# A change to a kernel

A Trainium2 kernel in raw Bass. Each change is traced through the code before it is run; then its result is given, and at the end why.

## The inputs

From the reference program:

~~~python
kernel_name = 'mk_gnn_resnorm_d4_gnn_r8_8f13f9'
~~~

The reference program's inputs, by name, type and shape:

~~~text
x: float32 [1250, 512]
src: int32 [21250]
dst: int32 [21250]
edge_type_32: int32 [21250]
edge_type_8: int32 [21250]
edge_weight: float32 [21250]
edge_weight1: float32 [21250, 1]
node_vec1: float32 [1250, 1]
L0_gnn_basis0: float32 [4, 512, 512]
L0_gnn_comp0: float32 [8, 4]
L0_gnn_bias0: float32 [512]
L0_gnn_loop0: float32 [512, 512]
L0_gnn_basis1: float32 [4, 512, 512]
L0_gnn_comp1: float32 [8, 4]
L0_gnn_bias1: float32 [512]
L0_gnn_loop1: float32 [512, 512]
L1_gnn_bases: float32 [8, 512, 512]
L1_gnn_w_comp: float32 [32, 8]
L1_gnn_h_bias: float32 [512]
L2_gnn_W1: float32 [512, 512]
L2_gnn_b1: float32 [512]
L2_gnn_W2: float32 [512, 512]
L2_gnn_b2: float32 [512]
L3_gnn_f_w1: float32 [64, 16]
L3_gnn_f_b1: float32 [16]
L3_gnn_f_w2: float32 [16, 16]
L3_gnn_f_b2: float32 [16]
L3_gnn_s1_w: float32 [4, 16, 512]
L3_gnn_s1_b: float32 [4, 512]
L3_gnn_b1_w: float32 [4, 16, 512]
L3_gnn_b1_b: float32 [4, 512]
L3_gnn_wq: float32 [4, 512, 512]
L3_gnn_bq: float32 [4, 512]
L3_gnn_wk: float32 [4, 512, 512]
L3_gnn_bk: float32 [4, 512]
L3_gnn_wv: float32 [4, 512, 512]
L3_gnn_bv: float32 [4, 512]
L3_gnn_wo: float32 [4, 512, 512]
L3_gnn_bo: float32 [4, 512]
L3_gnn_s2_w: float32 [4, 16, 512]
L3_gnn_s2_b: float32 [4, 512]
L3_gnn_b2_w: float32 [4, 16, 512]
L3_gnn_b2_b: float32 [4, 512]
L3_gnn_m_w1: float32 [4, 512, 512]
L3_gnn_m_b1: float32 [4, 512]
L3_gnn_m_w2: float32 [4, 512, 512]
L3_gnn_m_b2: float32 [4, 512]
~~~

## The kernel

This version passes the check below. Parts that the changes do not touch are left out, as marked.

~~~python
from dataclasses import dataclass
import concourse.bass as bass
from concourse import mybir
F32R = mybir.dt.float32r
F32, I32, BF16, F16 = mybir.dt.float32, mybir.dt.int32, mybir.dt.bfloat16, mybir.dt.float16
ALU = mybir.AluOpType
ACT = mybir.ActivationFunctionType
AX = mybir.AxisListType
ds = bass.ds
DVE = mybir.EngineType.DVE
P = 128
N = 1250
NT = -(-N // P)
NP = NT * P
D = 512
KC = D // P
E = 21250
T = -(-E // (4 * P)) * 4
SLOTS = {"L0a": 8, "L0b": 12, "L1": 11}
PAD_DST = NP - 1
HEADS, BLOCKS = 4, 4
DH = D // HEADS
HALF = NT // 2
# ... lines 24 to 29 left out
SPANS = [(c, min(512, NP - c)) for c in range(0, NP, 512)]
GROUPS = -(-NT // 4)
PER_GROUP = 2
QUERY_GROUPS = NT // PER_GROUP
QUERIES = PER_GROUP * P
PARTS = [(m, n) for m in range(2) for n in range(len(SPANS))]
PIECES_BEFORE = {0: [(3, 5, NT)], 1: [(4, 0, 5)], 2: [(4, 5, NT)]}
# ... lines 37 to 42 stand in the diff
        self.shift, self.nodes, self.tiles = shift, 1 << shift, tiles
        self.unroll = unroll
        self.windows = NP >> shift
        self.groups = T // tiles
        self.steps = -(-(self.groups + self.windows - 1) // unroll) * unroll
        assert self.steps - self.groups <= self.windows
PATH0, PATH1, PATHC = Path(5, 16), Path(4, 13), Path(7, 4, 4)
# ... lines 50 to 55 left out
    def inc(self):
        self.n += 1
        self.semaphore.total += self.unit
        return self.semaphore.sem, self.unit
# ... lines 60 to 65 left out
        self.nc, self.at, self.n = nc, -(-nc.sbuf_base // 64) * 64, 0
# ... lines 67 to 77 left out
        at = self.at
        loaded = self.new(name, shape)
        self.at = at
# ... lines 81 to 86 left out
        self.M = Arena(nc)
        self.semaphores = {}
        self.bank = [nc.alloc_psum_tensor(f"bank{b}", [P, 512], F32) for b in range(8)]
# ... lines 90 to 96 left out
        return self.nc.dram_tensor(name, (NP, D), F32, kind="Internal").ap()
# ... lines 98 to 103 left out
def split_matmul(pe, acc, lhs, rhs, start, stop):
    pe.matmul(acc, lhs[0], rhs[0], start=start, stop=False)
    pe.matmul(acc, lhs[0], rhs[1], start=False, stop=False)
    return pe.matmul(acc, lhs[1], rhs[0], start=False, stop=stop)
def prepare(C):
    nc, A, M = C.nc, C.A, C.M
    pe, act, dve, pool, sp = C.engines
    bank = C.bank
    C.ident = M.new("ident", [P, P])
    C.ones = M.new("ones", [P, P])
    C.zero = M.new("zero", [P, 1])
    C.eps = M.new("eps", [P, 1])
    flag = M.new("unsorted", [1, 1], I32)
    C.stat = M.new("ln_stats", [P, HALF, 6])
    C.mv = M.new("ln_mean_var", [P, HALF, 2])
    C.rstd = M.new("ln_rstd", [P, HALF, 1])
    C.big = M.new("big", [P, 1])
    C.after_small = M.at
    C.window_of_step = {p: M.new("window_of_step", [1, p.steps], I32) for p in (PATH0, PATH1, PATHC)}
    C.after_constants = M.at
    C.iota = iota = M.new("iota", [P, 2 * P])
    C.src_i = {PATH1: M.new("src_index", [P, PATH1.steps], I32)}
    C.place = {PATH1: M.new("place_in_window", [P, PATH1.steps])}
    C.coef = {"L1": M.new("coef_L1", [P, 8, PATH1.steps])}
    C.after_layer1_edges = M.at
    C.src_i[PATH0] = M.new("src_index", [P, PATH0.steps], I32)
    C.place[PATH0] = M.new("place_in_window", [P, PATH0.steps])
    C.place[PATHC] = M.new("place_in_window", [P, PATHC.steps * PATHC.tiles])
    C.src_f = M.new("src_float", [P, PATHC.steps * PATHC.tiles])
    C.coef["L0a"] = M.new("coef_L0a", [P, 4, PATH0.steps])
    C.coef["L0b"] = M.new("coef_L0b", [P, 4, PATH0.steps])
    C.kindT = {p: M.new("types_by_step", [P, len(chunks(p.steps)), P], BF16) for p in (PATH0, PATH1)}
    C.weights = {p: M.new("weights", [P, p.steps]) for p in (PATH0, PATH1)}
    C.ident16 = M.new("ident_16bit", [P, P], BF16)
    C.onehot = M.new("relation_onehot", [P, 2, 4 * P])
    shared = C.landed("comp_in"), C.event("relations_numbered")
    of0 = Coefficients(C, PATH0, 8, [(C.coef["L0a"], "L0_gnn_comp0"), (C.coef["L0b"], "L0_gnn_comp1")], (4, 5), (6, 7), *shared)
    C.of_layer1 = Coefficients(C, PATH1, 32, [(C.coef["L1"], "L1_gnn_w_comp")], (4,), (5, 6), *shared)
    of0.begin()
    C.after_edges = M.at
    iota_i = M.new("iota_int", [P, 2 * P], I32)
    group_i = M.new("group_int", [P, 2], I32)
    group = M.new("group", [P, 2])
# ... lines 147 to 157 left out
    this, after = (M.new(n, [P, 2, P], I32) for n in ("dst_this", "dst_after"))
# ... lines 159 to 178 left out
        for path in (PATH0, PATHC):
# ... lines 180 to 186 left out
    def load_groups(lists, signal):
        for name in ("src", "dst"):
            sp.dma_start(grouped_i[name][0:PATHC.groups], lists[name][0:T * P].rearrange(
                "(t q e) -> t q e", e=P, q=PATHC.tiles)).then_inc(*signal.inc())
# ... lines 191 to 215 left out
    def on_dve_first():
        for p in (PATH0, PATHC):
            dve.memset(ends[p][:], 0).then_inc(*cleared.inc())
        dve.memset(C.ident[:], 0.0).then_inc(*made.inc())
# ... lines 220 to 226 left out
        dve.tensor_copy(group[:], group_i[:]).then_inc(*made.inc())
# ... lines 228 to 231 left out
        dve.tensor_copy(C.ident16[:], C.ident[:]).then_inc(*made.inc())
# ... lines 233 to 235 left out
        for c, rows in chunks(T):
# ... lines 237 to 239 left out
        for c, rows in chunks(T):
# ... lines 241 to 243 left out
        for c, rows in chunks(T):
# ... lines 245 to 250 left out
        for c, rows in chunks(T):
# ... lines 252 to 257 left out
    space = M.at
    M.at = C.after_edges
    C.G0 = M.new("G", [P, PATH0.windows + 1, D])
    C.after_G = M.at
    M.at += 4 * (SLOTS["L0a"] * D + SELECTORS * P + BATCH * PATH0.nodes)
    C.counting = CountBuffers(C)
    C.counting.clear_above(C, C.G0, C.after_edges, space, made(3))
    M.at = space
# ... lines 266 to 275 left out
    def mark_steps(p):
        for c, rows in chunks(p.groups):
# ... lines 278 to 281 left out
        for c, rows in chunks(p.groups):
            for to in (onehot16, onehot):
                if p in to:
                    dve.tensor_tensor(to[p][0:rows, c, :], hit[p][0:rows, c, 1, :], hit[p][0:rows, c, 0, :],
                                      ALU.subtract).then_inc(*hot.inc())
    def convert_edges(names):
# ... lines 288 to 294 left out
        for n in names:
            for c, rows in chunks(T):
                dve.tensor_tensor(parts16[n][0:rows, c, 1, :], whole[n][0:rows, c, :], parts16[n][0:rows, c, 0, :],
                                  ALU.subtract).then_inc(*converted.inc())
    def convert_kinds(p):
        for c, rows in chunks(T):
# ... lines 301 to 339 left out
        C.marked = {PATH0: hot.now()}
        convert_edges(("src", "dst"))
        convert_kinds(PATH0)
        C.converted = {PATH0: converted.now()}
# ... lines 344 to 347 left out
        C.marked[PATHC], C.converted[PATHC] = hot.now(), converted.now()
# ... lines 349 to 353 left out
        C.marked[PATH1], C.converted[PATH1] = hot.now(), converted.now()
# ... lines 355 to 366 left out
        for m, (c, rows, h) in enumerate(parts):
# ... lines 368 to 398 left out
    C.tables_made = taken.now()
    C.counting.clear_below(C, C.G0)
def sort_edges(C, load_edges):
    nc, A, M = C.nc, C.A, C.M
# ... lines 403 to 409 left out
    before = M.new("comes_before", [P, piece])
# ... lines 411 to 417 left out
    counting, placed = C.event("sort_counting"), C.event("sort_placed")
    numbered = C.event("sort_numbered")
    def on_sp():
        row = A["dst"][0:T * P].rearrange("(a n) -> a n", a=1)
        sp.dma_start(all_dst[:], broadcast(row, T * P)).then_inc(*staged_in.inc())
# ... lines 423 to 435 left out
    def on_dve():
# ... lines 437 to 441 left out
        for t in range(T):
# ... lines 443 to 452 left out
            dve.scalar_tensor_tensor(before[:, 0:P], all_f[:, at:at + P], dst[:, t:t + 1], lower[:], ALU.is_equal,
                                     ALU.mult).then_inc(*counting.inc())
# ... lines 455 to 478 left out
class Coefficients:
    def __init__(self, C, path, relations, tables, spread_banks, pick_banks, comp_in, numbered):
        M = C.M
        self.C, self.path, self.relations, self.tables = C, path, relations, tables
# ... lines 483 to 487 left out
        self.cols = self.per * self.nb
# ... lines 489 to 495 left out
        C = self.C
# ... lines 497 to 499 left out
        C, at = self.C, 0
# ... lines 501 to 513 left out
    def block(self):
        C, dve, per, nb = self.C, self.C.dve, self.per, self.nb
        dve.wait_ge(*self.comp_in.now())
        dve.wait_ge(*self.numbered.now())
        dve.scalar_tensor_tensor(
            self.blocks[:], C.iota[:, 0:per].rearrange("p (q b) -> p q b", b=1).to_broadcast([P, per, nb]),
            self.step[:, 0:1], self.comp[:].rearrange("p (q b) -> p q b", q=1).to_broadcast([P, per, nb]),
            ALU.is_equal, ALU.mult).then_inc(*self.numbered.inc())
        self.blocked = self.numbered.now()
    def lay_pickers(self, copy, signal):
        C, groups = self.C, P // self.per
# ... lines 525 to 532 left out
    def spread(self, k):
        C, pe = self.C, self.C.pe
# ... lines 535 to 538 left out
        to = C.bank[self.spread_banks[k % len(self.spread_banks)]]
# ... lines 540 to 545 left out
    def compare(self, k):
        C, dve = self.C, self.C.dve
        cols = len(self.batches[k]) * P
# ... lines 549 to 554 left out
        C, pe = self.C, self.C.pe
# ... lines 556 to 567 left out
    def weigh(self, k):
        C, dve, b = self.C, self.C.dve, self.complete(k)
        first = b * self.per_bank * self.per
# ... lines 571 to 573 left out
        at = 0
        for out, _ in self.tables:
            m = out.shape[1]
            dve.tensor_tensor(
                out[:, :, first:first + n].rearrange("p b s -> p s b"), got[:, :, at:at + m],
                C.weights[self.path][:, first:first + n].rearrange("p (s b) -> p s b", b=1).to_broadcast([P, n, m]),
                ALU.mult).then_inc(*self.weighed.inc())
# ... lines 581 to 598 left out
        k, at = divmod(s, self.PACE)
# ... lines 600 to 604 left out
        k, at = divmod(s, self.PACE)
# ... lines 606 to 609 left out
FIRST_STEPS, BIAS_ROWS = 2, 33
BATCH = 4
SELECTORS = 3 * BATCH
def aggregate(C, path, nb, co, rows, G, slots, ready, free=(), cleared=0, counting=None,
# ... lines 614 to 620 stand in the diff
    if counting:
        grid, same = C.iota[:, 0:path.nodes], M.new("same_node", [P, BATCH, path.nodes])
    else:
        grid = bank[3][:, 0:path.nodes]
        same = bank[3][:, P:P + BATCH * path.nodes].rearrange("p (t n) -> p t n", t=BATCH)
    gathered = [C.landed(f"gathered{u}") for u in range(slots)]
# ... lines 627 to 634 left out
    tiles = [divmod(n, KC) for n in range(NT * KC)]
# ... lines 636 to 640 left out
    def gather(s):
        pool.indirect_dma_start(xs[:, s % slots, :], None, rows, bass.IndirectOffsetOnAxis(
            ap=C.src_i[path][:, s:s + 1], axis=0)).then_inc(*gathered[s % slots].inc())
    def on_pool():
# ... lines 645 to 652 left out
        for s in range(slots, steps):
            pool.wait_ge(*multiplied(s - slots + 1))
# ... lines 655 to 676 left out
    def on_pe():
        for token in ready:
            pe.wait_ge(*token)
        for s in range(steps):
            pe.wait_ge(*gathered[s % slots](s // slots + 1))
            if s % BATCH == 0:
                pe.wait_ge(*selected(s // BATCH + 1))
            if s >= banks:
                pe.wait_ge(*added(s - banks + 1))
            pe.matmul(bank[s % banks][:], sel[:, s % SELECTORS, :], xs[:, s % slots, :], start=True,
                      stop=True).then_inc(*multiplied.inc())
            if counting:
                c, q = divmod(s, PATHC.tiles)
                if q == 0:
                    pe.wait_ge(*hot(c + 1))
# ... lines 692 to 698 stand in the diff
            elif turns_after(s) is not None:
                turn(turns_after(s))
            for work in beside:
                work.beside_on_pe(s)
        if counting:
            pe.wait_ge(*summed(len(SPANS) * PATHC.steps))
        for j in range(NT) if counting else late:
            turn(j)
    def sign(s):
# ... lines 708 to 714 stand in the diff
            act.wait_ge(*token)
        for work in beside:
            work.lay(act.copy, zeroed_act)
        if cleared < path.windows + 1:
            act.copy(G[:, cleared:, :], C.zero[:].rearrange("p (n d) -> p n d", n=1).to_broadcast(
                [P, path.windows + 1 - cleared, D])).then_inc(*zeroed_act.inc())
# ... lines 721 to 730 left out
    def select(i):
        first, n = i * BATCH, min(BATCH, steps - i * BATCH)
        if first >= SELECTORS:
            dve.wait_ge(*multiplied(first - SELECTORS + n))
# ... lines 735 to 742 left out
        at = first % SELECTORS
        dve.tensor_tensor(
# ... lines 745 to 747 left out
            ALU.mult).then_inc(*selected.inc())
    def windows_of(p, first, n):
        return nc.values_load_multi_w_load_instructions(
            C.window_of_step[p][0:1, first:first + n], engines=[DVE], min_val=0, max_val=p.windows,
            skip_runtime_bounds_check_because="a table that the chip has made of sorted nodes")[1]
    def count_one_hot(c):
        if c >= 2:
            dve.wait_ge(*counted(PATHC.tiles * (c - 1)))
        places = C.place[PATHC][:, c * PATHC.tiles:(c + 1) * PATHC.tiles]
        dve.tensor_tensor(
            counting.oh_dst[:, c % 2, :, :],
            C.iota[:, 0:P].rearrange("p (t n) -> p t n", t=1).to_broadcast([P, PATHC.tiles, P]),
# ... lines 760 to 766 stand in the diff
        to = counting.count[:, ds(w, 1), col:col + width].rearrange("p a n -> p (a n)")
        dve.tensor_tensor(to, to, bank[2 + 3 * (c % 2) + m][:, 0:width], ALU.add).then_inc(*summed.inc())
    def on_dve():
        for token in ready:
            dve.wait_ge(*token)
        if not counting:
            dve.tensor_copy(grid, C.iota[:, 0:path.nodes]).then_inc(*laid.inc())
            dve.wait_ge(*laid(1))
        select(0)
        select(1)
        if counting:
            count_one_hot(0)
        if counting:
# ... lines 780 to 809 stand in the diff
    on_act()
    on_pe()
    on_dve()
    M.at = space
    if counting:
        C.count_store = CountStore(C, counting, summed.now())
    over = [multiplied.now()] + ([counted.now()] if counting else [])
    return Turned([taken.now()], taken(HALF * KC), over)
# ... lines 818 to 822 left out
class OwnProduct:
    PACE, FIRST = 15, 4
    def __init__(self, C, end, x, hT, weight, bias, ready):
        self.C, self.end, self.x, self.hT, self.source, self.bias, self.ready = C, end, x, hT, weight, bias, ready
        self.loop_in = C.landed("weights_in")
        self.multiplied, self.added = C.event("product"), C.event("residual_added")
    def lay(self, copy, signal):
        C, sp = self.C, self.C.sp
# ... lines 831 to 836 left out
        sp.dma_start(self.bias_rows[:], broadcast(self.bias, D)).then_inc(*self.loop_in.inc())
    def beside_on_pe(self, s):
        C, pe = self.C, self.C.pe
# ... lines 840 to 854 left out
class CountStore:
    def __init__(self, C, counting, summed):
        self.C, self.count, self.summed = C, counting.count, summed
        self.stored = C.landed("count_stored")
    def row(self, j):
# ... lines 860 to 868 left out
class Norm:
    def __init__(self, C):
        self.C = C
        self.chain, self.measured = C.event("ln_chain"), C.event("ln_measured")
        self.rooted, self.normed = C.event("ln_rooted"), C.event("ln_normed")
    def moments(self, tiles):
        C, dve, chain, n = self.C, self.C.dve, self.chain, len(tiles)
        for j in range(n):
            dve.bn_stats(C.stat[:, j, :], tiles[j]).then_inc(*chain.inc())
# ... lines 878 to 882 left out
        C, dve, chain = self.C, self.C.dve, self.chain
# ... lines 884 to 887 left out
        C, dve = self.C, self.C.dve
# ... lines 889 to 891 left out
        C, act = self.C, self.C.act
        act.wait_ge(*self.measured(time))
        act.activation(C.rstd[:, 0:n, :], C.rstd[:, 0:n, :], ACT.Sqrt).then_inc(*self.rooted.inc())
    def norm(self, tiles, time, free=()):
        C, dve, n = self.C, self.C.dve, len(tiles)
# ... lines 897 to 899 left out
        for j in range(n):
            dve.tensor_scalar(tiles[j], tiles[j], C.mv[:, j, 0:1], C.rstd[:, j, :], ALU.subtract,
                              ALU.mult).then_inc(*self.normed.inc())
class TransposeX:
    def __init__(self, C, x, xT, at):
        self.C, self.x, self.xT, self.at = C, x, xT, at
# ... lines 906 to 908 left out
        C = self.C
        C.count_stored = C.count_store.stored.now()
# ... lines 911 to 913 left out
        C, pe = self.C, self.C.pe
# ... lines 915 to 923 left out
    def on_act(self):
        act = self.C.act
        for j in range(0, NT, 2):
            act.wait_ge(*self.turned(j + 1))
            act.copy(*self.moved(j)).then_inc(*self.by_act.inc())
        act.wait_ge(*self.by_dve(NT // 2))
    def on_dve(self):
        C, dve = self.C, self.C.dve
# ... lines 932 to 935 left out
class Hidden:
    def __init__(self, C, h, hT, rows):
        self.C, self.h, self.hT, self.rows = C, h, hT, rows
# ... lines 939 to 953 left out
        C, pe = self.C, self.C.pe
# ... lines 955 to 964 left out
    def on_act(self, half):
        C, act = self.C, self.C.act
        act.wait_ge(*self.summed(half + 1))
        for j in range(half * HALF, (half + 1) * HALF):
# ... lines 969 to 972 left out
            if j % 2 == 0:
                act.wait_ge(*self.turned(j + 1))
                act.copy(*self.moved(j)).then_inc(*self.by_act.inc())
# ... lines 976 to 987 left out
class ResidualNorm:
    def __init__(self, C, tile, rows, loads=None):
        self.C, self.tile, self.rows, self.loads = C, tile, rows, loads
# ... lines 991 to 1034 left out
        C, dve = self.C, self.C.dve
# ... lines 1036 to 1041 left out
    def on_dve(self, half):
        tiles = [self.tile(j) for j in range(half * HALF, (half + 1) * HALF)]
# ... lines 1044 to 1046 left out
def transform(C, products, bias, turned, ready, epilogue, extra=None, beside=0, other=None):
    M, bank = C.M, C.bank
# ... lines 1049 to 1056 left out
    steps = [(half, m, k) for half in range(2) for m in range(len(products)) for k in range(KC)]
# ... lines 1058 to 1152 left out
        for row in (0, last):
# ... lines 1154 to 1206 left out
        M = C.M
        self.sign_src = M.new("sign_src", [P, PATHC.tiles, NP], BF16)
        self.oh_dst = M.new("onehot_dst", [P, 2, PATHC.tiles, P], BF16)
        self.iota16 = M.new("node_iota_16bit", [P, NP], F16)
# ... lines 1211 to 1214 left out
        self.first = -(-max(used - place, 0) // (4 * D))
# ... lines 1216 to 1238 left out
    nc, A, M = C.nc, C.A, C.M
    pe, act, dve, pool, sp = C.engines
    hidden_rows, x1_rows = C.rows("hidden_rows"), C.rows("x1_rows")
    C.x1_rows = x1_rows
    C.count_rows = nc.dram_tensor("count_rows", (P, NT * NP), F32, kind="Internal").ap()
    G, after_G, counting = C.G0, C.after_G, C.counting
# ... lines 1245 to 1290 left out
class Conditioning:
# ... lines 1292 to 1351 left out
    def bias(self, m):
# ... lines 1353 to 1355 left out
        for n, (c, width) in enumerate(SPANS):
            ins = act.activation(to[0:COND, c:c + width], C.bank[5 + n][0:COND, 0:width], ACT.Identity,
                                 bias=self.fb[:, m:m + 1])
        ins.then_inc(*self.biased.inc())
    def on_act(self, o):
# ... lines 1361 to 1371 left out
        if o == 26:
            act.wait_ge(*self.stacked(2))
            act.copy(self.cond_hi[:], C.condT[:]).then_inc(*self.halved.inc())
    def on_dve(self, o):
        C, dve, chain, ang, turn, sig = self.C, self.C.dve, self.chain, self.ang, self.turn, self.sig
        magic = 1.5 * 2.0 ** 23
        if o == 4:
# ... lines 1379 to 1385 left out
            dve.tensor_scalar(self.kf[:], self.kf[:], 1.0 / 16, None, ALU.mult).then_inc(*chain.inc())
        if o == 5:
            dve.wait_ge(*self.cond_in(5))
            dve.wait_ge(*chain.now())
            dve.tensor_scalar(ang[:], ang[:], self.kf[:], self.quarter[:], ALU.mult, ALU.add).then_inc(*chain.inc())
# ... lines 1391 to 1393 left out
        if o == 7:
            dve.wait_ge(*chain.now())
            dve.tensor_scalar(turn[:], turn[:], magic, None, ALU.subtract).then_inc(*chain.inc())
        if o == 8:
            dve.wait_ge(*chain.now())
            dve.tensor_tensor(ang[:], ang[:], turn[:], ALU.subtract).then_inc(*self.angled.inc())
# ... lines 1400 to 1406 left out
        if o == 14 + NP // GATED:
            dve.wait_ge(*chain.now())
            dve.tensor_tensor(self.hid[:], self.hid[:], sig[:], ALU.mult).then_inc(*self.gated.inc())
        if o == 28:
            dve.wait_ge(*self.halved(1))
            mid = slice(STACK[1], STACK[2])
            dve.tensor_tensor(C.condR[mid, :], C.condT[mid, :], self.cond_hi[mid, :].bitcast(F32),
                              ALU.subtract).then_inc(*chain.inc())
            for rows in (slice(0, STACK[1]), slice(STACK[2], STACKED)):
                dve.tensor_copy(C.condR[rows, :], self.cond_hi[rows, :].bitcast(F32)).then_inc(*chain.inc())
def layer_2(C):
# ... lines 1418 to 1430 left out
    differed, degree = C.event("count_differences"), C.event("degree_chain")
# ... lines 1432 to 1463 left out
    def turn_row(j):
        pe.wait_ge(*differed(2 * (j + 1)))
        for n in range(GROUPS * j, GROUPS * (j + 1)):
            _, i0, many = groups[n]
# ... lines 1468 to 1489 left out
    def turned_to(n):
        j, i0, many = groups[n]
        return (count[:, i0:i0 + many, j * P:(j + 1) * P],
                bank[3 + n % 2][:, 0:many * P].rearrange("p (q n) -> p q n", n=P))
    def on_act():
        for token in C.layer1_done:
            act.wait_ge(*token)
        for i in range(NT + LAG):
            if i < NT:
# ... lines 1499 to 1501 left out
                act.copy(xT[:, i % 2], bank[5 + i % 2][:].rearrange("p (k n) -> p k n", k=KC)).then_inc(*xT_act.inc())
            if 1 <= i <= NT:
                act.wait_ge(*by_w2(i))
                act.copy(z[:, i - 1, :], bank[(7, 0)[(i - 1) % 2]][:]).then_inc(*z_taken.inc())
# ... lines 1506 to 1509 left out
                    if n % 2 == 0:
                        act.wait_ge(*turned(n + 1))
                        act.mul(*turned_to(n), 0.5).then_inc(*turned_act.inc())
# ... lines 1513 to 1523 stand in the diff
        dve.wait_ge(*added.now())
        dve.tensor_tensor(x[:, i, :], x[:, i, :], biases[:, 0, :], ALU.add).then_inc(*degree.inc())
    def on_dve():
        norm.on_dve(1)
        dve.wait_ge(*bias_in(2))
        dve.tensor_tensor(biases[:, 0, :], biases[:, 0, :], biases[:, 1, :], ALU.add).then_inc(*degree.inc())
        dve.wait_ge(*degree(1))
        for i in range(NT + LAG):
# ... lines 1532 to 1535 left out
            if i >= LAG:
                for n in range(GROUPS * (i - LAG), GROUPS * (i - LAG + 1)):
                    if n % 2:
                        dve.wait_ge(*turned(n + 1))
                        dve.tensor_scalar(*turned_to(n), 0.5, None, ALU.mult).then_inc(*turned_dve.inc())
        dve.wait_ge(*degree.now())
        dve.tensor_scalar(C.rdeg[:], C.rdeg[:], 0.5, 1.0, ALU.mult, ALU.max).then_inc(*degree.inc())
        dve.wait_ge(*degree.now())
        dve.reciprocal(C.rdeg[:], C.rdeg[:]).then_inc(*degree.inc())
# ... lines 1545 to 1549 left out
def layer_3(C):
# ... lines 1551 to 1556 left out
    slots = M.new("values_and_heads", [P, HEADS + 1, NP])
    attnT = slots[:, 0:HEADS, :]
    M.at = C.keep2 + 2 * 4 * KC * NP
    V_lo = M.new("value_parts_lo", [P, HEADS + 1, NP], F32R)
# ... lines 1561 to 1572 left out
    V_hi = M.new("value_parts_hi", [P, 2, NP], F32R)
# ... lines 1574 to 1578 left out
    over = M.new("inverse_sums", [P, QUERIES])
# ... lines 1580 to 1583 left out
    prob = M.new("prob", [P, 2, N])
    PT = M.new("probT", [P, 2, 2, NT, QUERIES], F32R)
# ... lines 1586 to 1632 left out
    spread = C.event("row_sums_spread")
    moved_lo = C.event("turned_by_dve")
    turned, moved, attended = C.event("prob_turned"), C.event("probT_moved"), C.event("attended")
    left = C.event("attnT_left")
# ... lines 1637 to 1646 left out
    HID = len(hidden_tiles)
    LAST = 2 * BLOCKS
    def split_weights(src, hi, lo, signal):
        pool.tensor_copy(hi, src).then_inc(*rounded.inc())
        pool.wait_ge(*rounded.now())
        pool.tensor_tensor(lo, src, hi.bitcast(F32), ALU.subtract).then_inc(*signal.inc())
    def clear_modulation(a):
        if a:
            pool.wait_ge(*modulation_split(a))
        if a % 2 == 0 and a:
            pool.wait_ge(*left(QUERY_GROUPS * HEADS * (a // 2)))
# ... lines 1658 to 1667 left out
    def split_modulation(a):
# ... lines 1669 to 1674 left out
        pool.tensor_tensor(modw[lowest], mod_raw[lowest], modw[lowest].bitcast(F32),
                           ALU.subtract).then_inc(*modulation_split.inc())
# ... lines 1677 to 1705 left out
    def root_tile(s, j):
        act.wait_ge(*measured(s * NT + j + 1))
        act.activation(rstds[:, j, :], means[:, j, 1:2], ACT.Sqrt, bias=C.eps[:]).then_inc(*rooted.inc())
    def norm_tile(s, j):
# ... lines 1710 to 1713 left out
        act.activation(xn[j % 2] if s < LAST else normed_x[:, j, :], x[:, j, :], ACT.Identity,
                       bias=shifts[:, j, :], scale=rstds[:, j, :]).then_inc(*normed.inc())
    def round_tile(s, j):
        act.wait_ge(*y_turned(s * NT + j + 1))
        act.copy(yT_new[0][:, :, j * P:(j + 1) * P], turned_tile(j)).then_inc(*y_hi.inc())
# ... lines 1719 to 1722 left out
    def shift_tile(s, j):
# ... lines 1724 to 1726 left out
        dve.scalar_tensor_tensor(shifts[:, j, :], means[:, j, 0:1], -1.0, rstds[:, j, :], ALU.mult,
                                 ALU.mult).then_inc(*shifted.inc())
    def modulate(s, j):
# ... lines 1730 to 1734 left out
        dve.scalar_tensor_tensor(y[:, r, :], bank[2 + 2 * r][:], 1.0, xn[r], ALU.add, ALU.mult).then_inc(*modulated.inc())
        dve.wait_ge(*modulated.now())
        dve.tensor_tensor(y[:, r, :], y[:, r, :], bank[3 + 2 * r][:], ALU.add).then_inc(*modulated.inc())
    def low_tile(s, j):
        cols = slice(j * P, (j + 1) * P)
        dve.wait_ge(*y_hi(s * NT + j + 1))
        dve.tensor_tensor(yT_new[1][:, :, cols], turned_tile(j), yT_new[0][:, :, cols].bitcast(F32),
                          ALU.subtract).then_inc(*y_lo.inc())
# ... lines 1743 to 1746 left out
    def mask_on_act(j):
        if 1 <= j <= NT:
# ... lines 1749 to 1752 left out
            act.activation(missing_columns(b), count_columns(b), ACT.Relu, bias=C.big[:], scale=-NEG).then_inc(*unseen.inc())
# ... lines 1754 to 1756 left out
    def mask_on_dve(j):
# ... lines 1758 to 1761 left out
        if FIRST_MERGE <= j < NT + FIRST_MERGE:
            b = j - FIRST_MERGE
            dve.wait_ge(*logged(b + 1))
            dve.scalar_tensor_tensor(count_columns(b), count_columns(b), DH ** 0.5, missing_columns(b), ALU.mult,
                                     ALU.subtract).then_inc(*mask_made.inc())
    def join_first():
# ... lines 1768 to 1783 left out
        def on_act():
            for j in range(NT + 1):
                if j < NT:
                    act.wait_ge(*measured2(j + 1))
                    act.activation(rstds2[:, j, :], means2[:, j, 1:2], ACT.Sqrt, bias=C.eps[:]).then_inc(*rooted2.inc())
# ... lines 1789 to 1803 left out
        def on_dve():
            for j in range(NT + 1):
# ... lines 1806 to 1818 left out
                if j < NT:
# ... lines 1820 to 1822 left out
                    dve.scalar_tensor_tensor(shifts2[:, j, :], means2[:, j, 0:1], -1.0, rstds2[:, j, :], ALU.mult,
                                             ALU.mult).then_inc(*shifted2.inc())
# ... lines 1825 to 1840 left out
    def join(s):
        i, p = (s - 1) // 2, (s - 1) * NT
        def on_pe():
            if s < LAST:
                pe.wait_ge(*modulation_split(s + 1))
            for j in range(NT):
                if j >= ahead(s):
                    multiply_tile(s, j)
                if s < LAST:
# ... lines 1850 to 1852 left out
                    if j == 2 and s % 2:
                        pe.wait_ge(*left(QUERY_GROUPS * HEADS * (i + 1)))
# ... lines 1855 to 1867 left out
        def on_pool():
            for j in range(NT):
                pool.wait_ge(*lhs_hi(p + j + 1))
                pool.tensor_tensor(lhs_parts[:, j % 2, 1], attnT[:, :, j * P:(j + 1) * P],
                                   lhs_parts[:, j % 2, 0].bitcast(F32), ALU.subtract).then_inc(*lhs_lo.inc())
# ... lines 1873 to 1908 left out
    def part_lhs(s, j):
# ... lines 1910 to 1912 left out
        if s % 2:
            act.wait_ge(*left(QUERY_GROUPS * (HEADS * (i + 1) - 1) + j // PER_GROUP + 1))
        else:
            act.wait_ge(*relued(HID * i + KC * (j // 4 + 1)))
        act.copy(lhs_parts[:, j % 2, 0], attnT[:, :, j * P:(j + 1) * P]).then_inc(*lhs_hi.inc())
# ... lines 1918 to 1975 left out
        on_pool()
        on_pe()
        on_dve()
        on_sp()
# ... lines 1980 to 1997 stand in the diff
    def project_first(i):
        first = 6 * i * HEADS
        def on_pe():
            pe.wait_ge(*queries_keys_split(i * HEADS + 1))
            for u, (m, n) in enumerate(PARTS):
                if u < 2:
                    pe.wait_ge(*values_projected(NT * i + NT - 1 + u))
                if m:
                    pe.wait_ge(*qk_lo(first + u - 3 + 1))
# ... lines 2007 to 2018 left out
    def attention(i):
        def scores(h, t):
# ... lines 2021 to 2024 left out
            for n, (c, width) in enumerate(SEEN):
                if t == 0:
                    pe.wait_ge(*qk_hi(6 * head + len(SPANS) + n + 1))
                    pe.wait_ge(*qk_lo(6 * head + len(SPANS) + n + 1))
                ins = split_matmul(pe, bank[n][:, 0:width], [qk[0, part][:, t * P:(t + 1) * P] for part in range(2)],
                                   [qk[1, part][:, c:c + width] for part in range(2)], True, True)
            ins.then_inc(*scored.inc())
        def turn(h, t):
            g = (i * HEADS + h) * NT + t
            pe.wait_ge(*exped(g + 1))
# ... lines 2035 to 2049 stand in the diff
                pe.wait_ge(*value_parts(head + 1))
                if G >= 2:
                    pe.wait_ge(*left(G - 1))
# ... lines 2053 to 2060 stand in the diff
                    ins = pe.transpose(acc[:, QUERIES + t * P:QUERIES + (t + 1) * P],
                                       rsum[:, h % 2, first + t:first + t + 1].to_broadcast([P, P]), C.ident[:])
                ins.then_inc(*attended.inc())
        def on_pe():
            for h in range(HEADS):
# ... lines 2066 to 2087 left out
                else:
                    multiply_tile(2 * i + 1, 0)
                    turn(h, NT - 1)
                    values_of(h, 3, 5, NT)
                    multiply_tile(2 * i + 1, 1)
# ... lines 2093 to 2100 stand in the diff
            head = i * HEADS + h
            G, at = head * QUERY_GROUPS + t // PER_GROUP, t % PER_GROUP
            act.wait_ge(*turned(head * NT + t + 1))
            if h == 0 and t == PER_GROUP:
# ... lines 2105 to 2110 left out
        def move_lo(h, t):
# ... lines 2112 to 2114 left out
            for of, (hi, lo) in moves(h, t):
                ins = dve.tensor_tensor(lo, of, hi.bitcast(F32), ALU.subtract)
            ins.then_inc(*moved_lo.inc())
        def spread_sums(h, group):
            G = (i * HEADS + h) * QUERY_GROUPS + group
# ... lines 2120 to 2126 stand in the diff
            act.wait_ge(*modulation_split(2 * i + 2))
            for h in range(HEADS):
                head = i * HEADS + h
                for t in range(NT):
                    for before, group in leaving(t):
                        if h >= before:
                            spread_sums(h - before, group)
# ... lines 2134 to 2147 left out
                else:
                    move(h, NT - 1)
                    for group in (3, 4):
                        spread_sums(h, group)
# ... lines 2152 to 2154 left out
            dve.wait_ge(*exped(g + 1))
            dve.tensor_scalar(r, r, 0.5, None, ALU.max).then_inc(*normalizing.inc())
            dve.wait_ge(*normalizing.now())
            dve.reciprocal(r, r).then_inc(*inverted.inc())
# ... lines 2159 to 2166 stand in the diff
                dve.wait_ge(*mask_made(NT))
            for h in range(HEADS):
                head = i * HEADS + h
                for t in range(NT):
                    g, s = head * NT + t, t % 2
                    for before, group in leaving(t):
                        if h >= before:
                            leave(h - before, group)
# ... lines 2175 to 2185 left out
                    dve.tensor_scalar(nmax[:, s:s + 1], rmax[:, s:s + 1], -0.1 * NEG, -scale, ALU.max,
                                      ALU.mult).then_inc(*shift.inc())
# ... lines 2188 to 2237 left out
    def multiply_hidden(i):
        s = 2 * i + 1
        g = s * NT
        first = HID * i
# ... lines 2242 to 2248 stand in the diff
                    pe.wait_ge(*relued(first + u - 4 + 1))
                for k in range(KC):
                    cols = slice(o * P, (o + 1) * P)
                    ins = split_matmul(pe, bank[u % 4][:, 0:width], [inner_hi[:, k, cols], inner_lo[:, k, cols]],
                                       [part[:, k, c:c + width] for part in yT_new], k == 0, k == KC - 1)
                ins.then_inc(*hidden.inc())
                if u < 2:
                    turn_tile(s, NT - 2 + u)
        def on_act():
# ... lines 2258 to 2264 stand in the diff
                if u == 2 * KC - 1:
                    part_lhs(s + 1, 0)
                    part_lhs(s + 1, 1)
        def on_dve():
# ... lines 2269 to 2351 left out
def kernel(**inputs):
# ... lines 2353 to 2372 left out
    A = {n: nc.dram_tensor(f"in_{n}", a.shape, mybir.dt.from_np(a.dtype), kind="ExternalInput").ap()
# ... lines 2374 to 2378 left out
~~~

## The check

Each version is built for the chip and then run in the instruction-level simulator with its race detector on. The run must end, and the outputs must be finite and agree with the reference within bounds. A version can fail by a data race, a semaphore race, a deadlock, NaN or inf, wrong values, a read of memory that it has not written, or a refusal by the build. The simulator fills memory that was never written with NaN and refuses most reads of bytes that still belong to an earlier tile.

## Change 1, to the kernel above

~~~diff
--- before.py
+++ after.py
@@ -37,6 +37,7 @@
 PIECES = {3: [(0, 0, 5)], 4: [(0, 5, NT)], 5: [(1, 0, 5)], 6: [(1, 5, NT)], 7: [(2, 0, 5)], 8: [(2, 5, NT)],
           9: [(3, 0, 5)]}
 SEEN = [(c, min(512, N - c)) for c in range(0, N, 512)]
+SIGNS = [(c, min(512, N + 1 - c)) for c in range(0, N + 1, 512)]
 EDGE_INPUTS = ("src", "dst", "edge_type_8", "edge_type_32", "edge_weight", "edge_weight1")
 class Path:
     def __init__(self, shift, unroll, tiles=1):
@@ -614,7 +615,7 @@
               beside=()):
     nc, M, bank = C.nc, C.M, C.bank
     pe, act, dve, pool, sp = C.engines
-    space, steps, U = M.at, path.steps, path.unroll
+    space, steps = M.at, path.steps
     banks = 2 if counting else 3
     xs = M.new("gathered", [P, slots, D])
     sel = M.new("selector", [P, SELECTORS, P])
@@ -692,7 +693,7 @@
                     if c >= 2:
                         pe.wait_ge(*summed(len(SPANS) * (c - 1)))
                 pe.wait_ge(*signed(s + 1))
-                for m, (col, width) in enumerate(SPANS):
+                for m, (col, width) in enumerate(SIGNS):
                     ins = pe.matmul(bank[2 + 3 * (c % 2) + m][:, 0:width], counting.oh_dst[:, c % 2, q, :],
                                     counting.sign_src[:, q, col:col + width], start=q == 0, stop=q == PATHC.tiles - 1)
                 ins.then_inc(*counted.inc())
@@ -708,7 +709,7 @@
         q = s % PATHC.tiles
         if s >= PATHC.tiles:
             act.wait_ge(*counted(s - PATHC.tiles + 1))
-        act.activation(counting.sign_src[:, q, :], counting.iota16[:], ACT.Sign, bias=C.src_f[:, s:s + 1],
+        act.activation(counting.sign_src[:, q, 0:N + 1], counting.iota16[:, 0:N + 1], ACT.Sign, bias=C.src_f[:, s:s + 1],
                        scale=-1.0).then_inc(*signed.inc())
     def on_act():
         for token in ready:
@@ -760,7 +761,7 @@
             places.rearrange("p (t n) -> p t n", n=1).to_broadcast([P, PATHC.tiles, P]),
             ALU.is_equal).then_inc(*hot.inc())
     def count_add(c, m, w):
-        col, width = SPANS[m]
+        col, width = SIGNS[m]
         dve.wait_ge(*counted((c + 1) * PATHC.tiles))
         if c and m == 0:
             dve.wait_ge(*summed(len(SPANS) * c))
@@ -780,30 +781,30 @@
             dve.wait_ge(*counting.cleared)
         if free:
             dve.wait_ge(*zeroed_pool(1))
+        count_windows = []
         for s in range(steps):
             if s == cleared < path.windows + 1:
                 dve.wait_ge(*zeroed_act(1))
-            if s % U == 0:
-                windows = windows_of(path, s, U)
+            if s % BATCH == 0:
+                windows = windows_of(path, s, min(BATCH, steps - s))
                 if counting:
-                    count_windows = windows_of(PATHC, s // PATHC.tiles, U // PATHC.tiles)
-            if s % BATCH == 0:
+                    count_windows.append(windows_of(PATHC, s // PATHC.tiles, 1)[0])
                 if s // BATCH + 2 < batches:
                     select(s // BATCH + 2)
-                if counting and s // PATHC.tiles + 1 < PATHC.steps:
-                    count_one_hot(s // PATHC.tiles + 1)
+            if counting and s % PATHC.tiles == 2 and s // PATHC.tiles + 1 < PATHC.steps:
+                count_one_hot(s // PATHC.tiles + 1)
             dve.wait_ge(*multiplied(s + 1))
             if s:
                 dve.wait_ge(*added(s))
-            g = G[:, ds(windows[s % U], 1), :].rearrange("p w d -> p (w d)")
+            g = G[:, ds(windows[s % BATCH], 1), :].rearrange("p w d -> p (w d)")
             dve.tensor_tensor(g, g, bank[s % banks][:], ALU.add).then_inc(*added.inc())
             if counting:
                 c, m = divmod(s, PATHC.tiles)
-                if c % PATHC.unroll and m < len(SPANS):
-                    count_add(c - 1, m, count_windows[(c - 1) % PATHC.unroll])
-                if s % U == U - 1:
+                if c and m:
+                    count_add(c - 1, m - 1, count_windows[c - 1])
+                if s == steps - 1:
                     for m in range(len(SPANS)):
-                        count_add(c, m, count_windows[c % PATHC.unroll])
+                        count_add(c, m, count_windows[c])
             for work in beside:
                 work.beside_on_dve(s)
     on_pool()
@@ -1513,11 +1514,11 @@
     def difference(j):
         row = counted[:, j % RING, :]
         dve.wait_ge(*count_in[j % RING](j // RING + 1))
-        dve.tensor_tensor(C.rdeg[:, j:j + 1], row[:, 0:1], row[:, NP - 1:NP], ALU.subtract).then_inc(*degree.inc())
+        dve.tensor_tensor(C.rdeg[:, j:j + 1], row[:, 0:1], row[:, N:N + 1], ALU.subtract).then_inc(*degree.inc())
         dve.wait_ge(*degree.now())
-        dve.tensor_tensor(row[:, 0:NP - 1], row[:, 0:NP - 1], row[:, 1:NP], ALU.subtract).then_inc(*differed.inc())
+        dve.tensor_tensor(row[:, 0:N], row[:, 0:N], row[:, 1:N + 1], ALU.subtract).then_inc(*differed.inc())
         dve.wait_ge(*differed.now())
-        dve.memset(row[:, NP - 1:NP], 0.0).then_inc(*differed.inc())
+        dve.memset(row[:, N:NP], 0.0).then_inc(*differed.inc())
     def add(i):
         dve.wait_ge(*by_w1(i + 1))
         dve.tensor_tensor(x[:, i, :], x[:, i, :], bank[1 + i % 2][:], ALU.add).then_inc(*added.inc())
@@ -1980,18 +1981,18 @@
     def late_turns(i):
         return (1, 3) if i == 0 else (0, 1)
     def project_on_pe(m, n, source):
-        c, width = SPANS[n]
+        c, width = (SPANS, SEEN)[m][n]
         for k in range(KC):
             ins = split_matmul(pe, bank[n][:, 0:width], [hw_hi[:, m, k, :], hw_lo[:, m, k, :]],
                                [part[:, k, c:c + width] for part in source], k == 0, k == KC - 1)
         ins.then_inc(*queries_keys.inc())
     def project_on_act(m, n, nth):
-        c, width = SPANS[n]
+        c, width = (SPANS, SEEN)[m][n]
         act.wait_ge(*queries_keys(nth))
         act.activation(qk[m, 0][:, c:c + width], bank[n][:, 0:width], ACT.Identity,
                        bias=hb[:, m:m + 1]).then_inc(*qk_hi.inc())
     def project_on_dve(m, n, nth):
-        c, width = SPANS[n]
+        c, width = (SPANS, SEEN)[m][n]
         dve.wait_ge(*qk_hi(nth))
         dve.scalar_tensor_tensor(qk[m, 1][:, c:c + width], bank[n][:, 0:width], hb[:, m:m + 1],
                                  qk[m, 0][:, c:c + width].bitcast(F32), ALU.add, ALU.subtract).then_inc(*qk_lo.inc())
@@ -2035,15 +2036,18 @@
             if g:
                 pe.wait_ge(*moved(g))
                 pe.wait_ge(*moved_lo(g))
+            rows = min(P, N - t * P)
             for q in range(NT):
                 width = min(P, N - q * P)
-                ins = pe.transpose(bank[3 + q // 4][0:width, (q % 4) * P:(q % 4 + 1) * P],
-                                   prob[:, t % 2, q * P:q * P + width], C.ident[:])
+                ins = pe.transpose(bank[3 + q // 4][0:width, (q % 4) * P:(q % 4) * P + rows],
+                                   prob[0:rows, t % 2, q * P:q * P + width], C.ident[0:rows, 0:rows])
             ins.then_inc(*turned.inc())
+        def queries_of(group):
+            return min(QUERIES, N - group * QUERIES)
         def values_of(h, group, a, b):
             head = i * HEADS + h
             G = head * QUERY_GROUPS + group
-            first, acc = PER_GROUP * group, bank[6 + G % 2]
+            first, acc, many = PER_GROUP * group, bank[6 + G % 2], queries_of(group)
             if a == 0:
                 pe.wait_ge(*moved(head * NT + first + PER_GROUP))
                 pe.wait_ge(*moved_lo(head * NT + first + PER_GROUP))
@@ -2053,8 +2057,8 @@
             for q in range(a, b):
                 width = min(P, N - q * P)
                 keys = slice(q * P, (q + 1) * P)
-                ins = split_matmul(pe, acc[:, 0:QUERIES], [V_hi[0:width, h % 2, keys], V_lo[0:width, 1 + h, keys]],
-                                   [PT[0:width, G % 2, part, q, :] for part in range(2)], q == 0, q == NT - 1)
+                ins = split_matmul(pe, acc[:, 0:many], [V_hi[0:width, h % 2, keys], V_lo[0:width, 1 + h, keys]],
+                                   [PT[0:width, G % 2, part, q, 0:many] for part in range(2)], q == 0, q == NT - 1)
             if b == NT:
                 pe.wait_ge(*inverted(head * NT + first + PER_GROUP))
                 for t in range(PER_GROUP):
@@ -2093,8 +2097,9 @@
                     values_of(h, 4, 0, NT)
         def moves(h, t):
             G, at = (i * HEADS + h) * QUERY_GROUPS + t // PER_GROUP, t % PER_GROUP
-            cols = slice(at * P, (at + 1) * P)
-            return [(bank[3 + b][:, 0:many * P].rearrange("p (q n) -> p q n", n=P),
+            rows = min(P, N - t * P)
+            cols = slice(at * P, at * P + rows)
+            return [(bank[3 + b][:, 0:many * P].rearrange("p (q n) -> p q n", n=P)[:, :, 0:rows],
                      [PT[:, G % 2, part, 4 * b:4 * b + many, cols] for part in range(2)])
                     for b, many in ((0, 4), (1, 4), (2, 2))]
         def move(h, t):
@@ -2120,7 +2125,8 @@
             act.wait_ge(*attended(G + 1))
             if G:
                 act.wait_ge(*left(G))
-            act.copy(over[:], bank[6 + G % 2][:, QUERIES:2 * QUERIES]).then_inc(*spread.inc())
+            many = queries_of(group)
+            act.copy(over[:, 0:many], bank[6 + G % 2][:, QUERIES:QUERIES + many]).then_inc(*spread.inc())
         def leaving(t):
             return {1: [(1, 3)], 3: [(1, 4)], 5: [(0, 0)], 7: [(0, 1)], 9: [(0, 2)]}.get(t, [])
         def on_act():
@@ -2159,8 +2165,9 @@
         def leave(h, group):
             G = (i * HEADS + h) * QUERY_GROUPS + group
             dve.wait_ge(*spread(G + 1))
-            dve.tensor_tensor(slots[:, h, group * QUERIES:(group + 1) * QUERIES], bank[6 + G % 2][:, 0:QUERIES],
-                              over[:], ALU.mult).then_inc(*left.inc())
+            first, many = group * QUERIES, queries_of(group)
+            dve.tensor_tensor(slots[:, h, first:first + many], bank[6 + G % 2][:, 0:many], over[:, 0:many],
+                              ALU.mult).then_inc(*left.inc())
         def on_dve():
             dve.wait_ge(*copied(i + 1))
             if i == 0:
@@ -2242,7 +2249,7 @@
         def on_pe():
             pe.wait_ge(*inner_split((KC + 1) * (i + 1)))
             for u, (m, o) in enumerate(hidden_tiles):
-                c, width = SPANS[m]
+                c, width = SEEN[m]
                 if o == 0:
                     pe.wait_ge(*y_lo(g + min(4 * m + 4, NT)))
                 if u >= 4:
@@ -2258,7 +2265,7 @@
             act.wait_ge(*bias_in(2 * (i + 1)))
             act.wait_ge(*lhs_lo(g))
             for u, (m, o) in enumerate(hidden_tiles):
-                c, width = SPANS[m]
+                c, width = SEEN[m]
                 act.wait_ge(*hidden(first + u + 1))
                 act.activation(attnT[:, o, c:c + width], bank[u % 4][:, 0:width], ACT.Relu,
                                bias=mb[:, o:o + 1]).then_inc(*relued.inc())
~~~

### Trace

1. Hunks in order.
- `SIGNS`: spans over N+1 = 1251 columns: (0,512), (512,512), (1024,227).
- `aggregate`: `U` dropped. Count matmuls, the Sign activation and `count_add` narrowed to 1251 columns (`sign_src`, `iota16`, banks 2..7, `counting.count`).
- DVE loop: window loads per `BATCH`; `count_one_hot` moved to s%4==2; `count_add` moved (`hot`, `counted`, `summed`, `oh_dst`).
- `difference`: works on 0:N+1, and the memset covers N:NP.
- `project_*`: keys (m=1) use `SEEN`; queries keep `SPANS`.
- `turn`, `moves`: last query tile has rows = 1250−1152 = 98 (banks 3..5, `PT`).
- `values_of`, `spread_sums`, `leave`: last group has many = 1250−1024 = 226 (banks 6/7, `over`, `slots`).
- `multiply_hidden`: `SEEN` (banks 0..3, `attnT`).

2. Step counts. T = ceil(21250/512)·4 = 168. PATH0: windows 40, steps = ceil(207/16)·16 = 208. PATHC: groups 42, windows 10, steps = ceil(51/4)·4 = 52, and 52·4 = 208 agrees with PATH0, taken as the counting path. PATH1: windows 80, steps = ceil(247/13)·13 = 247. The last batch starts at s=244 and loads min(4,3) = 3 windows; `windows[s % BATCH]` reaches index 2 at s=246. In range.

3. `count_windows`. The append at s=4c makes entry c. `count_add(c-1, m-1, count_windows[c-1])` runs at s=4c+1..4c+3 for c=1..51, covering counts 0..50 with spans 0, 1, 2. At s=207, count 51 gets all three spans. `summed` totals 52·3 = 156, which equals the final PE wait `summed(len(SPANS) * PATHC.steps)`. The order on `summed` stays count-major, so `summed(3*(c-1))` still means counts 0..c−2 are added. That frees banks 2+3(c%2)+m before PE rewrites them at s=4c.

4. Can the new order deadlock between DVE and PE?
- PE at s=4c waits for `hot(c+1)`. DVE now issues `count_one_hot(c)` at the top of step 4c−2.
- Before that, DVE has waited for at most `multiplied(4c-2)` (PE step 4c−3), `counted(4(c-1))` (the adds of count c−2, and the wait inside `count_one_hot`), and `select`'s earlier `multiplied`. All come from PE steps below 4c.
- PE at 4c also needs `summed(3(c-1))`, issued by DVE step 4c−1, which needs `multiplied(4c)` from PE step 4c−1. Also below 4c.
- With c=2: PE step 8 issues its main matmul after `added(7)`, then waits for `hot(3)` from DVE step 6 and `summed(3)` from DVE step 7. DVE step 7 needs PE steps ≤7.
- First trip: `hot(1)` comes before the loop; `hot(2)` comes at s=2. Last trip: s=202 issues `count_one_hot(51)`, and s=206 is refused since 52 is not below 52. `hot` totals 52.
No cycle forms.

5. `oh_dst[:, c % 2]` overwrite: `dve.wait_ge(*counted(PATHC.tiles * (c - 1)))` covers all matmuls of count c−2, the previous readers. The `count` read-modify-write across counts on the same window is ordered by `summed(len(SPANS) * c)` at m==0; spans within a count are disjoint. Both lines survive the move.

6. Counts. The sign matmuls read `sign_src[:, q, 1024:1251]`, written by the activation over 0:1251. `count` columns 1251..1279 receive nothing and keep their cleared value; the clear at lines 1216–1238 is left out. `difference` reads columns 0..1250 only. Sources are below 1250, so the sign at column 1250 is −1, as it was at 1279, and `rdeg` keeps its value. The memset of N:NP follows `differed.now()`, and `differed` still gets two increments per row, matching `differed(2 * (j + 1))`. Differences at columns 1250..1278 were zero before, so the values agree.

7. Keys. `scores` reads `qk[1, part][:, c:c + width]` over `SEEN`, which is what is now written. Queries are read as `qk[0]` to column 1280 and are still written over `SPANS`. `PARTS` keeps six parts, so the `qk_hi` and `qk_lo` counts stand.

8. `turn` at t=9. The input is `prob[0:98, ..., width]` with a 98×98 identity, and the output is [width, 98] at column offset (q%4)·128. It starts at partition 0, is fp32 and lies within one bank. `moves` reads [:, many, 0:98] of the same banks. Partitions 98..127 of the q=9 block in bank 5 are read although this transpose writes only 0:98. That was so before the change, and the count matmuls and other work filled bank 5 on all partitions; the `PT` rows copied from there are excluded by `PT[0:width, ...]`.

9. `values_of`, group 4. It reads `PT[..., 0:226]`: columns 0:128 come from t=8 and 128:226 from t=9 (`cols = slice(128, 226)`). All are written. The float32r moving width is 226, even, and the passing `scores` already runs width 226 through `split_matmul`; the Trainium skill does not say more about float32r widths. `start` at q==0 clears the written bits of the bank. The `rsum` transposes still write QUERIES:2·QUERIES, and `spread_sums` reads 256:482, inside that range. `leave` reads `over[:, 0:226]` after `spread(G+1)`.

10. Who writes `slots[:, h, 1250:1280]` now? Before the change, `leave` wrote group 4 up to 1280 and the Relu wrote up to 1280. After it, neither does. Readers still take full tiles:
- `act.copy(lhs_parts[:, j % 2, 0], attnT[:, :, j * P:(j + 1) * P])` in `part_lhs`;
- `pool.tensor_tensor(..., attnT[:, :, j * P:(j + 1) * P], ...)` in `join`.
At j=9 both read 1152:1280 for slots 0..3. The name `values_and_heads`, the fifth slot, and `V_lo[0:width, 1 + h, keys]` suggest that raw values are staged in `slots[:, 1+h]`, with head h's output going to slot h one place below. On that layout slots 1..4 may be filled over whole key tiles of 128 columns, but slot 0 holds no values. The value projection and `clear_modulation` (lines 1658–1667, 1918–1975) are left out, so no other writer can be confirmed. The waits `left(QUERY_GROUPS * HEADS * (a // 2))` in `clear_modulation` show some buffer shared with attention, but its name is not printed.

11. First occurrence. In block i=0, `part_lhs(1, 9)` waits for `left(5·3 + 4 + 1) = left(20)`, the last `leave`. It then reads `slots[:, 0, 1250:1280]`. Among the printed lines, `slots` comes from `M.new` in `layer_3` on arena space that earlier layers used, and its writers `leave` and the Relu now stop at column 1250. Those 30 columns per partition therefore still belong to an earlier tile or were never written, and the simulator refuses such a read. This does not depend on the schedule.

12. Hidden product: it reads `yT_new[:, k, c:c+226]`, which is written per whole tile, and the `hidden` and `relued` counts are unchanged. Its narrower Relu only extends the gap found in step 10.

13. Weighing. The aggregation rewrite closes on its waits (steps 3–5), and the narrowed PSUM and `PT` accesses match their writers (steps 7–9). The remaining fault is the full-tile read of `attnT` at j=9 over columns 1250:1280, which no printed line writes after the change. A build refusal over the window registers or the 227-wide bf16 matmul is possible, but no printed line shows one. The forecast is a refused read of stale or unwritten SBUF in `part_lhs`, unless an omitted line fills slot 0.

Verdict before the run: it reads memory that it has not written, or goes out of bounds (chance of passing: 36 in 100).

### Result

The version read memory that it had not written, or went out of bounds.

~~~text
RuntimeError: Attempt to read data for sbuf tensor values_and_heads_160_29578 (id: 165) accessed memory that's potentially conflicting with
  - x_by_w2_155_28999 (line 74, 
~~~

## Trying a fix

Steps 10 and 11 found this. `values_and_heads_160_29578` (id 165) is `slots`; `x_by_w2_155_28999`, placed at line 74, is the earlier tile whose bytes remain. The message is cut before the reader; `part_lhs` at j=9 is likely. `leave` must fill columns 1250:1280 before `left` rises.

~~~diff
--- before.py
+++ after.py
@@ -2167,4 +2167,6 @@
             dve.wait_ge(*spread(G + 1))
             first, many = group * QUERIES, queries_of(group)
+            if many < QUERIES:
+                dve.memset(slots[:, h, first + many:NP], 0.0)
             dve.tensor_tensor(slots[:, h, first:first + many], bank[6 + G % 2][:, 0:many], over[:, 0:many],
                               ALU.mult).then_inc(*left.inc())
~~~

For group 4 the `memset` fills the 30 columns of slot h that `leave` no longer writes, behind the same `spread` wait and ahead of the same `left` increment, so its footprint is the passing kernel's. The narrower Relu leaves those zeros in place for the next read. As in `move_lo`, only the last instruction signals, and no count changes. The remaining risk is a later fault that this read hid. Chance of passing: 83 in 100.

The patched version passed the check.

The run confirms that columns 1250:1280 were what the check refused; the patched version was not run on a chip. The patch cures the fault: padding reads zeros under the same wait and signal, and every narrowing stays. It adds one `memset` per head in each block. "`leave` must fill" is too strong: full-tile reads in `part_lhs` and `join` could be narrowed instead, untested here. That `part_lhs` was the refused reader remains a guess.

## Why change 1 failed

The checker's rule decides the case: it refuses most reads of bytes that still belong to an earlier tile. In the kernel before the change, the full-width `leave`, ordered by `left`, protected the whole-tile reads.

The Trainium skill's page "PSUM — Partial Sum Buffer" says that the first matmul of a group clears status bits, not data. Widening `leave` alone would therefore multiply older data in bank columns 226:256 by older columns of `over`. The stale columns belong to padding nodes, so likely only the checker objects; `multiply_tile` is left out, so harm on a chip is not settled.

The trace in hindsight. Steps 10 and 11 decided it, and they hold on the reader's width and the missing writer.

The staging of values in `slots[:, 1+h]` in step 10 was a guess from names, and the message names no slot. The failing run settles that omitted lines do not fill the whole gap. The passing run settles that the build accepts the window loads and the 227-wide matmul.

The patched version keeps the narrower Relu of step 12, so it is no fault once `leave` has written those columns. Step 6 rested on the left-out clear, and step 9 leaned on the passing `scores` width; the patched version passed with both unchanged.

To carry over. When a change trims writes from the padded size to the true size (1280 to 1250), list every reader of that buffer that still reaches past the true size, as whole tiles of 128 do here. Check that some line writes the pad columns under the buffer's own name before each such read, with no other tile written to those bytes in between, or narrow that read.
